# A change to a kernel

A Trainium2 kernel in raw Bass. Each change is traced through the code before it is run; then its result is given, and at the end why.

## The inputs

From the reference program:

~~~python
kernel_name = 'mk_macaron_d1_jaxref_r8_a2d548'
~~~

The reference program's inputs, by name, type and shape:

~~~text
L0_attn_x: float32 [16, 256, 128]
L0_attn_ln_w: float32 [128]
L0_attn_ln_b: float32 [128]
L0_attn_wq: float32 [16, 128, 8]
L0_attn_wk: float32 [16, 128, 8]
L0_attn_wv: float32 [16, 128, 8]
L0_attn_wo: float32 [128, 128]
L0_ffn_ln1_weight: float32 [128]
L0_ffn_ln1_bias: float32 [128]
L0_ffn_ln2_weight: float32 [128]
L0_ffn_ln2_bias: float32 [128]
L0_ffn_qkv_weight: float32 [256, 128]
L0_ffn_proj_weight: float32 [128, 128]
L0_ffn_router_weight: float32 [128, 8]
L0_ffn_moe_w1: float32 [8, 128, 512]
L0_ffn_moe_w2: float32 [8, 512, 128]
~~~

## The kernel

This version passes the check below. Parts that the changes do not touch are left out, as marked.

~~~python
from contextlib import ExitStack
import numpy as np
import concourse.bass as bass
from concourse import mybir
F32 = mybir.dt.float32
BF16 = mybir.dt.bfloat16
U32 = mybir.dt.uint32
I32 = mybir.dt.int32
ALU = mybir.AluOpType
ACT = mybir.ActivationFunctionType
AX = mybir.AxisListType
P = 128
EPS = 1e-5
HEADS, HD = 16, 8
# ... lines 15 to 17 left out
def done(n):
    return n + (1 + CREDIT)
class Chain:
    def __init__(self, engine, sem):
        self.engine, self.sem, self.n = engine, sem, 0
# ... lines 23 to 40 left out
def macaron_kernel(nc, x, at_ln_w, at_ln_b, wq, wk, wv, wo, ln1_w, ln1_b, ln2_w, ln2_b,
                   qkv_w, proj_w, router_w, moe_w1, moe_w2, out, stages=3):
    S, B, D = x.shape
    NT = S * B // P
    HALVES = B // P
# ... lines 46 to 58 left out
    q_parts = nc.dram_tensor("q_parts", [S, 3, D, B], BF16).ap()
    k_parts = nc.dram_tensor("k_parts", [S, 3, D, B], BF16).ap()
    zero_rows = nc.dram_tensor("zero_rows", [3, HEADS * B], BF16).ap()
    ctx = ExitStack()
    with ctx:
# ... lines 64 to 73 left out
        banks = [ctx.enter_context(nc.psum_tensor(f"bank{i}", [P, 512], F32)) for i in range(2)]
        st_ps = [ctx.enter_context(nc.psum_tensor(f"pair{i}", [P, 2, 512], F32)) for i in range(2)]
        banks += [ctx.enter_context(nc.psum_tensor(f"bank{i}", [P, 512], F32)) for i in (2, 3)]
# ... lines 77 to 79 left out
        kT = sb("kT", [P, S, B])
        V = sb("V", [P, NT, D])
        prodQ = [sb(f"prodQ{i}", [P, S, B]) for i in range(2)]
        prodV = [sb(f"prodV{i}", [P, S, D]) for i in range(2)]
# ... lines 84 to 90 left out
        before = sb("before", [P, P])
# ... lines 92 to 110 left out
        with nc.Block() as block:
            N_LOADS = 16
            @block.sync
            def _(sp):
                sp.dma_start(X[:, :, :], xv).then_inc(loads, 16)
                sp.dma_start(prodV[0][:, 0:2, :], qkv_w.rearrange("(a p) f -> p a f", p=P)).then_inc(loads, 16)
# ... lines 117 to 135 left out
            def _(pool):
# ... lines 137 to 161 left out
                pool.affine_select(out=sel, in_=sel, compare_op=ALU.is_ge, fill=0.0,
                                   base=0, pattern=[[-HD, HEADS]], channel_multiplier=1).then_inc(consts, 1)
                pool.wait_ge(consts, 3)
                pool.affine_select(out=sel, in_=sel, compare_op=ALU.is_ge, fill=0.0,
                                   base=HD - 1, pattern=[[HD, HEADS]], channel_multiplier=-1).then_inc(consts, 1)
# ... lines 167 to 180 left out
            def _(dve):
                dve.wait_ge(wt_ps, 1)
                src = banks[0][:, 0:2 * P].rearrange("f (g c) -> f g c", c=4 * HD)
# ... lines 184 to 245 left out
        def ffn_half(half, last):
            L = f"f{half}"
            def sm(name):
                return sem(f"{L}_{name}")
            queue = queues[half]
            G = NT // 4
# ... lines 252 to 255 left out
            pqk, pv = st_ps, [banks[2], banks[3]]
            with nc.Block() as block:
                @block.sync
                def _(sp):
                    for c in credited:
                        sp.sem_inc(c, CREDIT)
                @block.vector
                def _(dve):
                    def normalise(n, u):
                        dve.wait_ge(zT_ps, done(n - 2))
                        for k in range(4):
                            j = n * 4 + k
                            ins = dve.tensor_scalar(stageZ[u][:, k, :], X[:, bass.ds(j, 1), :],
                                                    mean[:, bass.ds(j, 1)], r01[:, bass.ds(j, 1)],
                                                    ALU.subtract, ALU.mult)
                        ins.then_inc(z_ready, 1)
                        for k in range(4):
                            j = n * 4 + k
                            dve.tensor_scalar(H2[:, bass.ds(j, 1), :], X[:, bass.ds(j, 1), :],
                                              mean[:, bass.ds(j, 1)], r0[:, bass.ds(j, 1)],
                                              ALU.subtract, ALU.mult)
                    def keep_k(n, u):
                        dve.wait_ge(qk_ps, done(n))
                        dve.tensor_copy(kT[:, bass.ds(n * 2, 2), :],
                                        pqk[u][:, 1, :].rearrange("p (s b) -> p s b", s=2)).then_inc(k_copied, 1)
# ... lines 281 to 283 left out
                def _(pe):
                    def turn(n, u):
# ... lines 286 to 290 left out
                    def project(n, u):
                        pe.wait_ge(zT_ready, done(n))
                        pe.wait_ge(q_copied, done(n - 2))
                        pe.wait_ge(k_copied, done(n - 2))
                        pe.matmul(pqk[u][:, 0, :], WqT[:, :], stageT[u][:, :], start=True, stop=True)
                        pe.matmul(pqk[u][:, 1, :], WkT[:, :], stageT[u][:, :], start=True, stop=True).then_inc(qk_ps, 1)
                        pe.wait_ge(v_copied, done(n - 2))
                        for k in range(4):
                            ins = pe.matmul(pv[u][:, k * P:(k + 1) * P], stageT[u][:, k * P:(k + 1) * P],
                                            WvT[:, :], start=True, stop=True)
                        ins.then_inc(v_ps, 1)
                    ahead_of(pe, G, turn, project)
                @block.scalar
                def _(act):
# ... lines 305 to 309 left out
                    def keep_qv(n, u):
                        act.wait_ge(qk_ps, done(n))
                        act.activation(qT[:, bass.ds(n * 2, 2), :],
                                       pqk[u][:, 0, :].rearrange("p (s b) -> p s b", s=2), ACT.Copy).then_inc(q_copied, 1)
# ... lines 314 to 319 left out
            first = {s: groups.index((s, 0)) for s in range(S)}
# ... lines 321 to 339 left out
            with nc.Block() as block:
                @block.vector
                def _(dve):
                    chain = Chain(dve, own)
                    def qk_product(s):
                        n = 2 * (s // 2 + 1)
                        if s >= 2:
                            dve.wait_ge(red_ps, first[s - 2] + n_groups[s - 2])
                        dve.tensor_tensor(prodQ[s % 2][:, 0:n, :], bcast(qT[:, s, :], 1, n), kT[:, 0:n, :],
                                          ALU.mult).then_inc(prod_ready, 1)
                    def centre(s):
                        n = s + 1
                        dve.wait_ge(sc_ready, first[s] + n_groups[s])
                        chain(dve.tensor_reduce(mx[:, :, :], sc[s % 4][:, :, 0:n, :].rearrange("p a t h -> p a h t"),
                                                AX.X, ALU.max))
                        dve.tensor_tensor(sc[s % 4][:, :, 0:n, :], sc[s % 4][:, :, 0:n, :], bcast(mx[:, :, :], 2, n),
                                          ALU.subtract).then_inc(centred, 1)
                    def normalise(s):
                        n = s + 1
                        dve.wait_ge(exped, s + 1)
                        chain(dve.tensor_reduce(den[:, :, :], sc[s % 4][:, :, 0:n, :].rearrange("p a t h -> p a h t"),
                                                AX.X, ALU.add))
                        chain(dve.reciprocal(den[:, :, :], den[:, :, :]))
                        dve.tensor_tensor(sc[s % 4][:, :, 0:n, :], sc[s % 4][:, :, 0:n, :], bcast(den[:, :, :], 2, n),
                                          ALU.mult).then_inc(probs_ready, 1)
# ... lines 365 to 373 left out
                    def add(s):
                        dve.wait_ge(y_ps, s + 1)
                        h = H2[:, 2 * s:2 * s + 2, :]
                        dve.tensor_tensor(h, h, pY[:, 0:B].rearrange("p (a f) -> p a f", a=HALVES),
                                          ALU.add).then_inc(added, 1)
# ... lines 379 to 392 left out
                    def choose(m):
# ... lines 394 to 411 left out
                        dve.tensor_tensor(tiny[3][:, a:b], tops[1], tops[0], ALU.subtract).then_inc(gap, 1)
# ... lines 413 to 458 left out
                def _(pe):
# ... lines 460 to 471 left out
                    def to_columns(s):
                        for g in range(n_groups[s]):
                            n = first[s] + g
# ... lines 475 to 482 left out
                    def sum_pv(s, a):
# ... lines 484 to 486 left out
                        for t in range(s + 1):
                            ins = pe.matmul(pO[:, a * P:(a + 1) * P], prodV[a][:, t, :], ident[:, :],
                                            start=(t == 0), stop=(t == s))
                        ins.then_inc(pv_used, 1)
                    def project(s):
                        pe.wait_ge(o_sb, s + 1)
                        if s:
                            pe.wait_ge(added, s)
                        for a in range(HALVES):
                            ins = pe.matmul(pY[:, a * P:(a + 1) * P], attnT[s % 2][:, a * P:(a + 1) * P],
                                            WpT[:, :], start=True, stop=True)
                        ins.then_inc(y_ps, 1)
# ... lines 499 to 525 left out
                    for i in range(LAGS):
# ... lines 527 to 534 left out
                        if 0 <= i - 4 < S:
                            project(i - 4)
# ... lines 537 to 542 left out
                def _(pool):
                    pool.wait_ge(filled, 16 * 3)
                    for m in range(BATCHES):
                        for k in range(2):
                            pool.wait_ge(placed, 2 * m + k + 1)
                            for j in range(BT * m, BT * (m + 1)):
                                pool.indirect_dma_start(
                                    queue, bass.IndirectOffsetOnAxis(ap=put_at[k][:, j:j + 1], axis=0),
# ... lines 551 to 554 left out
                def _(act):
                    for i in range(LAGS):
                        if i < S:
                            for g in range(n_groups[i]):
                                n, m = first[i] + g, 32 * units(i, g)
# ... lines 560 to 569 left out
                        if i < S:
                            for g in range(n_groups[i]):
                                n, m = first[i] + g, units(i, g)
# ... lines 573 to 575 left out
                                for par in range(2):
                                    src = banks[2 + n % 2][:, 2 * par * P:2 * (par + 1) * P]
                                    src = src.rearrange("p (a j h) -> p a j h", a=HALVES, h=32)[:, :, 0:m, 0:HEADS]
                                    t0 = 8 * g + par
                                    ins = act.activation(sc[i % 4][:, :, t0:t0 + 2 * m - 1:2, :], src, ACT.Copy)
                                ins.then_inc(sc_ready, 1)
                        if 0 <= i - 3 < S:
# ... lines 583 to 586 left out
                            act.activation(attnT[s % 2][:, :], pO[:, 0:B], ACT.Copy).then_inc(o_sb, 1)
# ... lines 588 to 600 left out
            w_in = [sm(f"w_in{u}") for u in range(2)]
            xe_in = [sm(f"xe_in{u}") for u in range(2)]
            ye_out = [sm(f"ye_out{u}") for u in range(2)]
            counted, choice_own = sm("counted"), sm("choice_own")
            xeT_ps, xeT_ready, h_ps, h_ready, y2_ps, y2_copied, ye_free, at_ready = credited = [sm(n) for n in (
                "xeT_ps", "xeT_ready", "h_ps", "h_ready", "y2_ps", "y2_copied", "ye_free", "at_ready")]
            px, py = [banks[0], banks[1]], [banks[2], banks[3]]
            with nc.Block() as block:
                @block.sync
                def _(sp):
                    for c in credited:
                        sp.sem_inc(c, CREDIT)
                    with sp.Fori(0, NPAIR) as i:
                        for u in range(2):
                            sp.wait_ge(y2_ps, done(i * NC2 + (u * NCH - NCH - 1)))
                            sp.dma_start(w1s[u], moe_w1[bass.ds(i * 2 + u, 1), :, :].rearrange("e p f -> p (e f)"))\
                              .then_inc(w_in[u], 16)
                            sp.dma_start(w2s[u], moe_w2[bass.ds(i * 2 + u, 1), :, :]
                                         .rearrange("e (c p) f -> p (e c) f", p=P)).then_inc(w_in[u], 16)
                            for c in range(NCH):
# ... lines 621 to 624 left out
                                sp.dma_start(xe[q % 2], queue[bass.ds(n * CH, CH), :]
                                             .rearrange("(a p) f -> p a f", p=P)).then_inc(xe_in[q % 2], 16)
                @block.tensor
                def _(pe):
                    def turn(i, q):
# ... lines 630 to 657 left out
                    turn(0, 0)
                    up(0, 0)
                    turn(0, 1)
                    with pe.Fori(0, NPAIR - 1) as i:
                        for q in range(NC2):
                            up(i, q + 1)
                            turn(i, q + 2)
                            down(i, q)
                    for q in range(NC2):
                        if q + 1 < NC2:
                            up(NPAIR - 1, q + 1)
                        if q + 2 < NC2:
                            turn(NPAIR - 1, q + 2)
                        down(NPAIR - 1, q)
                @block.scalar
                def _(act):
                    with act.Fori(0, NPAIR) as i:
# ... lines 675 to 682 left out
                def _(dve):
                    def scale(i, q):
# ... lines 685 to 687 left out
                        dve.tensor_scalar(xeT[b], px[b][:, 0:CH], lnp[:, 2:3], lnp[:, 3:4],
                                          ALU.mult, ALU.add).then_inc(xeT_ready, 1)
                        i, q = i + q // NC2, q % NC2
                        dve.wait_ge(ye_free, done(n - NCH))
                        dve.tensor_scalar(choice[b][:, :], xe[b][:, :, FIRST],
                                          rank_of[:, bass.ds(i * 2 + q // NCH, 1)], float(N),
                                          ALU.not_equal, ALU.mult).then_inc(choice_own, 1)
                        dve.wait_ge(choice_own, n + 1)
                        dve.tensor_tensor(answer_at[q % NCH][:, :], choice[b][:, :], xe[b][:, :, TOKEN], ALU.add)\
# ... lines 697 to 704 left out
                    with dve.Fori(0, NPAIR - 1) as i:
# ... lines 706 to 713 left out
                def _(pool):
                    with pool.Fori(0, NPAIR) as i:
                        for q in range(NC2):
                            n = i * NC2 + q
                            pool.wait_ge(y2_copied, done(n))
                            pool.sem_inc(counted, 1)
                            for a in range(2):
                                pool.indirect_dma_start(
                                    answers, bass.IndirectOffsetOnAxis(ap=answer_at[q % NCH][:, a:a + 1], axis=0),
                                    ye[q % 2][:, a * D:(a + 1) * D], None, bounds_check=2 * N - 1, oob_is_err=False)\
                                    .then_inc(ye_out[q % 2], 16)
                            if q:
                                pool.wait_ge(ye_out[(q - 1) % 2], i * (32 * NCH) + 32 * ((q - 1) // 2 + 1))
                                pool.sem_inc(ye_free, 1)
                        pool.wait_ge(ye_out[(NC2 - 1) % 2], i * (32 * NCH) + 32 * NCH)
                        pool.sem_inc(ye_free, 1)
            PIECE = 4
            got = [sm(f"got{k}") for k in range(NT // PIECE)]
            mixed, own2, stored = sm("mixed"), sm("own2"), sm("stored")
            rows = [m[:, :, :].rearrange("p s (a f) -> p (s a) f", f=D) for m in (qT, kT)]
            by_choice = answers.rearrange("(k n p) f -> k p n f", k=2, p=P)
            with nc.Block() as block:
                @block.vector
                def _(dve):
                    chain = Chain(dve, own2)
                    for j in range(NT):
                        dve.wait_ge(got[j // PIECE], 32)
                        for k in range(2):
                            chain(dve.scalar_tensor_tensor(H2[:, j, :], rows[k][:, j, :], gate[k][:, j:j + 1],
                                                           H2[:, j, :], ALU.mult, ALU.add))
                        dve.scalar_tensor_tensor(X[:, j, :], H2[:, j, :], 0.5, X[:, j, :], ALU.mult, ALU.add)\
# ... lines 745 to 752 left out
                def _(sp):
# ... lines 754 to 756 left out
                    if last:
# ... lines 758 to 761 left out
        PART_Q, PART_K = (0, 0, 1, 1, 0, 2), (0, 1, 0, 1, 2, 0)
        MROW = 64
        KB = B // P
        flat = "p s b -> p (s b)"
        stack_space = [prodQ[0][:, :, :], prodQ[1][:, :, :], H2[:, :, :].rearrange("p n f -> p (n f)")
                       .rearrange("p (s b) -> p s b", s=S)]
        qs, ks = ([m.rearrange(flat)[:, w * 2048:(w + 1) * 2048].bitcast(BF16)
                   .rearrange("p (h t) -> p h t", h=HEADS) for m in stack_space] for w in range(2))
        PT = [prodV[i // 2][:, :, :].rearrange(flat)[:, (i % 2) * 1024:(i % 2 + 1) * 1024]
              .rearrange("p (j c) -> p j c", j=2) for i in range(4)]
        Vp = [qT[:, 4 * i:4 * i + 4, :].rearrange(flat).rearrange("p (a h c) -> p a h c", a=KB, c=32)
# ... lines 773 to 779 stand in the diff
        mx3 = kT[:, 5, 0:3 * HEADS].rearrange("p (h c) -> p h c", c=3)
        negm = kT[:, 6, 0:KB * HEADS].rearrange("p (a h) -> p a h", a=KB)
        rec = kT[:, 7, 0:KB * 4].rearrange("p (a j) -> p a j", a=KB)
        m_rest = [kT[0:HEADS, 8 + i, :] for i in range(2)]
        m_parts = kT[0:HEADS, 10:12, :].rearrange(flat).bitcast(BF16)[:, 0:3 * B].rearrange("p (c t) -> p c t", c=3)
        def attention_half():
# ... lines 786 to 791 stand in the diff
                    "z_ready", "zT_ps", "zT_ready", "qk_ps", "hi_ready", "rest_ready", "mid_ready", "lo_ready",
                    "v_ps", "v_copied", "parts_out")]
            coef, q_out, k_out, counted_groups = sm("coef"), sm("q_out"), sm("k_out"), sm("counted_groups")
            ln_own = sm("ln_own")
            pz = [banks[0], banks[1]]
            pqk, pv = st_ps, [banks[2], banks[3]]
            with nc.Block() as block:
                @block.sync
# ... lines 800 to 817 stand in the diff
                    dve.tensor_scalar(grow[:, :], r0[:, :], 1.0, None, ALU.add)
                    dve.tensor_tensor(shift[:, :], mean[:, :], r0[:, :], ALU.mult).then_inc(coef, 1)
                    dve.wait_ge(coef, 1)
                    def normalise(n, u):
                        dve.wait_ge(zT_ps, done(n - 2))
                        for k in range(4):
                            j = n * 4 + k
                            ins = dve.tensor_scalar(stageZ[u][:, k, :], X[:, bass.ds(j, 1), :],
                                                    mean[:, bass.ds(j, 1)], r01[:, bass.ds(j, 1)],
                                                    ALU.subtract, ALU.mult)
                        ins.then_inc(z_ready, 1)
                        for k in range(4):
                            j = n * 4 + k
                            dve.tensor_scalar(X[:, bass.ds(j, 1), :], X[:, bass.ds(j, 1), :],
                                              grow[:, bass.ds(j, 1)], shift[:, bass.ds(j, 1)],
# ... lines 833 to 858 stand in the diff
                        pe.wait_ge(z_ready, done(n))
                        pe.wait_ge(zT_ready, done(n - 2))
                        for k in range(4):
                            ins = pe.transpose(pz[u][:, k * P:(k + 1) * P], stageZ[u][:, k, :], ident[:, :])
                        ins.then_inc(zT_ps, 1)
                    def project(n, u):
                        pe.wait_ge(zT_ready, done(n))
                        pe.wait_ge(rest_ready, done(n - 2))
                        pe.matmul(pqk[u][:, 0, :], Wqa[:, :], stageT[u][:, :], start=True, stop=True)
                        pe.matmul(pqk[u][:, 1, :], Wka[:, :], stageT[u][:, :], start=True, stop=True).then_inc(qk_ps, 1)
                        pe.wait_ge(v_copied, done(n - 2))
                        for k in range(4):
                            ins = pe.matmul(pv[u][:, k * P:(k + 1) * P], stageT[u][:, k * P:(k + 1) * P],
                                            Wva[:, :], start=True, stop=True)
                        ins.then_inc(v_ps, 1)
                    ahead_of(pe, G, turn, project)
                @block.scalar
                def _(act):
# ... lines 877 to 881 left out
                    def high_parts(n, u):
                        act.wait_ge(qk_ps, done(n))
                        act.wait_ge(parts_out, done(n - 2))
                        for w in range(2):
                            ins = act.activation(parts[w][u][:, 0, :], pqk[u][:, w, :], ACT.Copy)
                        ins.then_inc(hi_ready, 1)
                        act.wait_ge(v_ps, done(n))
                        act.activation(V[:, bass.ds(n * 4, 4), :],
                                       pv[u][:, :].rearrange("p (k f) -> p k f", k=4), ACT.Copy)\
# ... lines 891 to 920 stand in the diff
                sequence(At(0, 0), True, False)
                with engine.Fori(0, (S - 4) // 3) as i:
                    for c in range(1, 4):
                        sequence(At(i, c), False, False)
                for b in range(S - 3, S):
                    sequence(At(0, b), False, b == S - 1)
            with nc.Block() as block:
                @block.sync
# ... lines 929 to 942 stand in the diff
                            sp.dma_start(qs[at.v][MROW + c:MROW + c + 1, :, :], m_parts[:, c:c + 1, :])\
                              .then_inc(m_in[at.v], 16)
# ... lines 945 to 973 stand in the diff
                    def spread_v(at):
                        wait_count(pv_done, done((at.b - 2) * PAIRS - 1))
                        for a in range(KB):
                            ins = pool.tensor_copy(Vp[at.v][:, a, :, 0:HD],
                                                   V[:, bass.ds(at.b * KB + a, 1), :]
                                                   .rearrange("p a (h d) -> p (a h) d", d=HD))
                        ins.then_inc(vp_ready, 1)
                    def sequence(at, first, last):
                        for pr in range(PAIRS):
                            wait_count(exp_done, done(at.b * PAIRS + pr))
# ... lines 984 to 987 left out
                            if pr == 3 and not last:
                                spread_v(at.next())
                    spread_v(At(0, 0))
                    all_sequences(pool, sequence)
                @block.tensor
                def _(pe):
                    def scores(at, h):
                        n = at.b * HEADS + h
                        ps, q, k = s_bank[h % 2], qs[at.v][:, h, :], ks[at.v][:, h, :]
                        if h == 0:
                            pe.wait_ge(stack_in[at.v], (at.turn + 1) * PERB)
                        pe.wait_ge(s_max, done(n - 2))
                        pe.matmul(ps[:, 0:2 * P], identb[:, :], causal[:, :], start=True, stop=False,
                                  skip_group_check=True)
                        pe.matmul(ps[:, 0:P], q[:, 0:P], k[:, 0:P], start=False, stop=False, skip_group_check=True)
                        pe.matmul(ps[:, P:2 * P], q[:, P:2 * P], k[:, P:2 * P], start=False, stop=False,
                                  skip_group_check=True)
                        pe.matmul(ps[:, 2 * P:3 * P], q[:, P:2 * P], k[:, 0:P], start=False, stop=True,
                                  skip_group_check=True).then_inc(s_ps, 1)
# ... lines 1007 to 1012 left out
                    def scores_t(at, pr):
                        n = at.b * PAIRS + pr
                        if pr == 0:
                            pe.wait_ge(m_in[at.v], at.turn * 48 + 48)
                        pe.wait_ge(exp_done, done(n - 2))
                        for j in range(2):
                            h = 2 * pr + j
                            ps, q, k = st_ps[pr % 2][:, j, :], qs[at.v][:, h, :], ks[at.v][:, h, :]
                            pe.matmul(ps[:, 0:B], k[:, 0:P], q, start=True, stop=True)
                            ins = pe.matmul(ps[:, B:B + P], k[:, P:2 * P], q[:, P:2 * P], start=True, stop=True)
                        ins.then_inc(st_done, 1)
                    def weighted_sum(at, pr):
                        n = at.b * PAIRS + pr
                        pe.wait_ge(masked, done(n))
                        if pr == 0:
                            pe.wait_ge(vp_ready, done(at.b))
                        if pr % 2 == 0:
                            pe.wait_ge(sums_copied, done(at.b * 4 + (pr // 2 - 1)))
                        for j in range(2):
                            h = 2 * pr + j
                            o = pv_bank[32 * (h % 4):32 * (h % 4) + 32, 0:B]
                            pe.matmul(o, Vp[at.v][:, 0, h, :], PT[pr % 4][:, j, 0:B], start=True, stop=False)
                            ins = pe.matmul(o[:, P:B], Vp[at.v][:, 1, h, :], PT[pr % 4][:, j, B:B + P],
                                            start=False, stop=True)
                        ins.then_inc(pv_done, 1)
# ... lines 1038 to 1044 left out
                    def turn_heads(at, skipped=0):
                        pe.wait_ge(heads_done, done(at.b * 4 + 3))
                        pe.wait_ge(shared_free, done(use(at.b + 1, TURN) - 1 - skipped))
# ... lines 1048 to 1050 left out
                    def project(at, skipped=0):
                        pe.wait_ge(outT_ready, done(at.b))
                        pe.wait_ge(shared_free, done(use(at.b + 1, OUT) - 1 - skipped))
                        for a in range(KB):
                            ins = pe.matmul(shared[:, a * P:(a + 1) * P], heads_outT[:, a * P:(a + 1) * P],
                                            Woa[:, :], start=True, stop=True)
                        ins.then_inc(shared_ps, 1)
                    def sequence(at, first, last):
                        before_, next_ = at.next(-1), at.next()
                        for pr in range(PAIRS):
                            todo = maxima_at(at, pr)
# ... lines 1062 to 1073 stand in the diff
                                if pr == 2:
# ... lines 1075 to 1089 stand in the diff
                        scores(At(0, 1), h)
                    maxima_rows(0, 0)
                    all_sequences(pe, sequence)
                    at = At(0, S - 1)
                    weighted_sum(at, PAIRS - 2)
                    sums_to_tokens(at, 2, 1)
# ... lines 1096 to 1102 stand in the diff
                        act.wait_ge(pv_done, done(at.b * PAIRS + (2 * g + 1)))
                        act.wait_ge(shared_ps, done(sum_use(at.b, g - 2) - skipped if g >= 2
                                                 else sum_use(at.b - 1, g + 2)))
                        act.activation(sums[g % 2], pv_bank[:, 0:B], ACT.Copy).then_inc(sums_copied, 1)
                    def copy_heads(at, skipped=0):
                        act.wait_ge(shared_ps, done(use(at.b + 1, TURN) - skipped))
                        act.activation(heads_outT, shared[:, 0:B], ACT.Copy).then_inc(shared_free, 1)
                        act.wait_ge(shared_free, done(use(at.b + 1, TURN) - skipped))
                        act.sem_inc(outT_ready, 1)
                    def sequence(at, first, last):
                        for pr in range(PAIRS):
                            n = at.b * PAIRS + pr
# ... lines 1115 to 1118 left out
                            if pr == 1 and not first:
                                copy_sums(at.next(-1), 3)
                            if pr == 3 and not first:
                                copy_heads(at.next(-1))
                            if pr in (3, 5, 7):
                                copy_sums(at, (pr - 3) // 2, last)
                    all_sequences(act, sequence)
                    copy_sums(At(0, S - 1), 3, 1)
                    copy_heads(At(0, S - 1), 1)
                @block.vector
                def _(dve):
                    def maxima(b, h):
                        n = b * HEADS + h
                        if h == 0:
                            dve.wait_ge(m_ready, done(b - 1))
                        dve.wait_ge(s_ps, done(n))
                        dve.tensor_reduce(mx3[:, h, :], s_bank[h % 2][:, 0:3 * P].rearrange("p (c t) -> p c t", c=3),
                                          AX.X, ALU.max, negate=True).then_inc(s_max, 1)
# ... lines 1137 to 1140 left out
                    def split_maxima(at, n):
                        dve.wait_ge(shared_ps, done(n))
                        src = shared[0:HEADS, 0:B]
                        if at.c:
                            last_ = at.next(-1)
                            dve.wait_ge(m_in[last_.v], last_.turn * 48 + 48)
                        own = at.b * 2
                        dve.tensor_copy(m_parts[:, 0, :], src).then_inc(dve_own, 1)
                        dve.wait_ge(dve_own, done(own))
                        dve.tensor_tensor(m_rest[0], src, m_parts[:, 0, :], ALU.subtract).then_inc(shared_free, 1)
                        dve.wait_ge(shared_free, done(n))
                        dve.tensor_copy(m_parts[:, 1, :], m_rest[0]).then_inc(dve_own, 1)
                        dve.wait_ge(dve_own, done(own + 1))
                        dve.tensor_tensor(m_parts[:, 2, :], m_rest[0], m_parts[:, 1, :], ALU.subtract)\
                           .then_inc(mp_ready, 1)
                    def normalise(at, g, skipped=0):
                        dve.wait_ge(shared_ps, done(sum_use(at.b, g) - skipped))
                        src = shared[:, 0:B].rearrange("p (a j c) -> p a j c", a=KB, c=32)
                        dve.reciprocal(rec, src[:, :, :, HD]).then_inc(rec_ready, 1)
                        dve.wait_ge(rec_ready, done(at.b * 4 + g))
                        out_ = heads_out[at.v][:, :, 32 * g:32 * g + 32].rearrange("p a (j d) -> p a j d", d=HD)
                        dve.tensor_tensor(out_, src[:, :, :, 0:HD], bcast(rec, 3, HD), ALU.mult)\
                           .then_inc(heads_done, 1)
                        dve.wait_ge(heads_done, done(at.b * 4 + g))
                        dve.sem_inc(shared_free, 1)
                    def add(at, skipped=0):
                        dve.wait_ge(shared_ps, done(use(at.b + 1, OUT) - skipped))
                        xb = X[:, bass.ds(at.b * KB, KB), :]
                        dve.tensor_tensor(xb, xb, shared[:, 0:B].rearrange("p (a f) -> p a f", a=KB), ALU.add)\
                           .then_inc(shared_free, 1)
# ... lines 1171 to 1193 stand in the diff
                    for h in range(HEADS // 2):
                        maxima(1, h)
                    split_maxima(At(0, 0), 0)
                    all_sequences(dve, sequence)
# ... lines 1198 to 1204 stand in the diff
                    @block.sync
                    def _(sp):
                        sp.dma_start(outv, X[:, :, :]).then_inc(stored, 16)
                        sp.wait_ge(stored, 16)
        ffn_half(0, stages == 1)
        if stages >= 2:
            recycle_semaphores()
# ... lines 1212 to 1219 left out
def kernel(**inputs):
# ... lines 1221 to 1230 left out
    for i, (shape, dtype) in enumerate(_OUTS):
# ... lines 1232 to 1237 left out
~~~

## The check

Each version is built for the chip and then run in the instruction-level simulator with its race detector on. The run must end, and the outputs must be finite and agree with the reference within bounds. A version can fail by a data race, a semaphore race, a deadlock, NaN or inf, wrong values, a read of memory that it has not written, or a refusal by the build. The simulator fills memory that was never written with NaN and refuses most reads of bytes that still belong to an earlier tile.

## Change 1, to the kernel above

~~~diff
--- before.py
+++ after.py
@@ -773,7 +773,7 @@
               for i in range(3)]
         parts = [[kT[:, 3 * (2 * w + i):3 * (2 * w + i) + 3, :].rearrange(flat).bitcast(BF16)
                   .rearrange("p (c n) -> p c n", c=3) for i in range(2)] for w in range(2)]
-        rest = [kT[:, 12 + 2 * w:14 + 2 * w, :].rearrange(flat) for w in range(2)]
+        rest = [[m[:, 4 * w:4 * w + 4, :].rearrange(flat) for m in prodV] for w in range(2)]
         sums = [kT[:, i, :] for i in range(2)]
         heads_out = [kT[:, i, :].rearrange("p (a f) -> p a f", a=KB) for i in (2, 3, 13)]
         heads_outT = kT[:, 4, :]
@@ -786,6 +786,23 @@
             def sm(name):
                 return sem(f"at_{name}")
             grow, shift = tiny[0], tiny[1]
+            class At:
+                def __init__(self, i, c):
+                    self.i, self.c = i, c
+                    self.b, self.v, self.turn = i * 3 + c, c % 3, i + c // 3
+                def next(self, k=1):
+                    return At(self.i, self.c + k)
+            PERB = 13 * 16
+            cleared = sm("cleared")
+            stack_in = [sm(f"stack_in{u}") for u in range(3)]
+            def load(sp, at):
+                for r in range(6):
+                    for stack, src, p_ in ((qs, q_parts, PART_Q), (ks, k_parts, PART_K)):
+                        sp.dma_start(stack[at.v][HD * r:HD * (r + 1), :, :],
+                                     src[bass.ds(at.b, 1), p_[r], :, :]
+                                     .rearrange("a (h d) t -> d (a h) t", d=HD)).then_inc(stack_in[at.v], 16)
+                sp.dma_start(qs[at.v][MROW:MROW + 3, :, :].rearrange("p h t -> p (h t)"), zero_rows)\
+                  .then_inc(stack_in[at.v], 16)
             G = NT // 4
             z_ready, zT_ps, zT_ready, qk_ps, hi_ready, rest_ready, mid_ready, lo_ready, v_ps, v_copied, \
                 parts_out = credited = [sm(n) for n in (
@@ -800,18 +817,25 @@
                 def _(sp):
                     for c in credited:
                         sp.sem_inc(c, CREDIT)
-                    with sp.Fori(0, G // 2) as i:
+                    def send(i, u):
+                        n = i * 2 + u
+                        sp.wait_ge(lo_ready, done(n))
+                        for w, (dst, s_) in enumerate(((q_parts, q_out), (k_parts, k_out))):
+                            for b in range(2):
+                                sp.dma_start(dst[bass.ds(i * 4 + (2 * u + b), 1), :, :, :]
+                                             .rearrange("a c f t -> f (a c) t"),
+                                             parts[w][u][:, :, b * B:(b + 1) * B]).then_inc(s_, 16)
+                        sp.wait_ge(q_out, n * 32 + 32)
+                        sp.wait_ge(k_out, n * 32 + 32)
+                        sp.sem_inc(parts_out, 1)
+                    send(0, 0)
+                    sp.wait_ge(cleared, 2)
+                    load(sp, At(0, 0))
+                    load(sp, At(0, 1))
+                    send(0, 1)
+                    with sp.Fori(1, G // 2) as i:
                         for u in range(2):
-                            n = i * 2 + u
-                            sp.wait_ge(lo_ready, done(n))
-                            for w, (dst, s_) in enumerate(((q_parts, q_out), (k_parts, k_out))):
-                                for b in range(2):
-                                    sp.dma_start(dst[bass.ds(i * 4 + (2 * u + b), 1), :, :, :]
-                                                 .rearrange("a c f t -> f (a c) t"),
-                                                 parts[w][u][:, :, b * B:(b + 1) * B]).then_inc(s_, 16)
-                            sp.wait_ge(q_out, n * 32 + 32)
-                            sp.wait_ge(k_out, n * 32 + 32)
-                            sp.sem_inc(parts_out, 1)
+                            send(i, u)
                 @block.vector
                 def _(dve):
                     input_norm(dve, ln_own)
@@ -833,26 +857,45 @@
                                               ALU.mult, ALU.subtract)
                     def leave_rest(n, u):
                         dve.wait_ge(hi_ready, done(n))
-                        dve.wait_ge(lo_ready, done(n - 1))
+                        dve.wait_ge(lo_ready, done(n - 2))
                         for w in range(2):
-                            ins = dve.tensor_tensor(rest[w], pqk[u][:, w, :], parts[w][u][:, 0, :], ALU.subtract)
+                            ins = dve.tensor_tensor(rest[w][u], pqk[u][:, w, :], parts[w][u][:, 0, :], ALU.subtract)
                         ins.then_inc(rest_ready, 1)
                     ahead_of(dve, G, normalise, leave_rest)
                 @block.gpsimd
                 def _(pool):
+                    for m in stack_space[0:2]:
+                        pool.memset(m, 0.0)
+                    pool.drain().then_inc(cleared, 1)
+                    pool.wait_ge(cleared, 1)
+                    for k_ in ks[0:2]:
+                        ins = pool.memset(k_[MROW:MROW + 3, :, :], 1.0)
+                    ins.then_inc(cleared, 1)
+                    pool.wait_ge(cleared, 2)
                     with pool.Fori(0, G // 2) as i:
                         for u in range(2):
                             n = i * 2 + u
                             pool.wait_ge(rest_ready, done(n))
                             pool.sem_inc(counted_groups, 1)
                             for w in range(2):
-                                ins = pool.tensor_copy(parts[w][u][:, 1, :], rest[w])
+                                ins = pool.tensor_copy(parts[w][u][:, 1, :], rest[w][u])
                             ins.then_inc(mid_ready, 1)
                             pool.wait_ge(mid_ready, done(n))
                             for w in range(2):
-                                ins = pool.tensor_tensor(parts[w][u][:, 2, :], rest[w], parts[w][u][:, 1, :],
+                                ins = pool.tensor_tensor(parts[w][u][:, 2, :], rest[w][u], parts[w][u][:, 1, :],
                                                          ALU.subtract)
                             ins.then_inc(lo_ready, 1)
+                    pool.memset(stack_space[2], 0.0)
+                    for v in Vp:
+                        pool.memset(v, 0.0)
+                    pool.drain().then_inc(cleared, 1)
+                    pool.wait_ge(cleared, 3)
+                    pool.memset(ks[2][MROW:MROW + 3, :, :], 1.0).then_inc(cleared, 1)
+                    pool.wait_ge(cleared, 4)
+                    for v in Vp:
+                        ins = pool.memset(v[:, :, :, HD:HD + 1], 1.0)
+                    ins.then_inc(cleared, 1)
+                    pool.wait_ge(cleared, 5)
                 @block.tensor
                 def _(pe):
                     def turn(n, u):
@@ -891,30 +934,24 @@
                            .then_inc(v_copied, 1)
                     ahead_of(act, G, scale, high_parts)
             PAIRS = HEADS // 2
-            PERB = 13 * 16
             LAG = 2
             def maxima_at(at, pr):
                 of, h = (at.next(), HEADS // 2 + 2 * pr) if pr < PAIRS // 2 else (at.next(2), 2 * pr - HEADS // 2)
                 return [(of, h), (of, h + 1)] if exists(of) else []
-            cleared, counted = sm("cleared"), sm("counted")
-            stack_in = [sm(f"stack_in{u}") for u in range(3)]
+            counted = sm("counted")
             m_in = [sm(f"m_in{u}") for u in range(3)]
             s_ps, s_max, m_ready, mp_ready, st_done, exp_done, masked, pv_done, sums_copied, vp_ready, \
                 shared_ps, shared_free, heads_done, outT_ready, rec_ready, dve_own = credited = [sm(n) for n in (
                     "s_ps", "s_max", "m_ready", "mp_ready", "st_done", "exp_done", "masked", "pv_done",
                     "sums_copied", "vp_ready", "shared_ps", "shared_free", "heads_done", "outT_ready", "rec_ready", "dve_own")]
             s_bank, pv_bank, shared = [banks[0], banks[1]], banks[2], banks[3]
-            SUM2, SUM3, TURN, OUT, MAXIMA, SUM0, SUM1 = range(7)
+            SUM2, SUM3, TURN, MAXIMA, OUT, SUM0, SUM1 = range(7)
             def use(b, k):
+                if k == MAXIMA and isinstance(b, int) and b == 0:
+                    return 1
                 return b * 7 + (k - 3)
             def sum_use(b, g):
                 return use(b, SUM0 + g) if g < 2 else use(b + 1, SUM2 + g - 2)
-            class At:
-                def __init__(self, i, c):
-                    self.i, self.c = i, c
-                    self.b, self.v, self.turn = i * 3 + c, c % 3, i + c // 3
-                def next(self, k=1):
-                    return At(self.i, self.c + k)
             def exists(at):
                 return not isinstance(at.b, int) or at.b < S
             def all_sequences(engine, sequence):
@@ -929,14 +966,6 @@
                 def _(sp):
                     for c in credited:
                         sp.sem_inc(c, CREDIT)
-                    def load(at):
-                        for r in range(6):
-                            for stack, src, p_ in ((qs, q_parts, PART_Q), (ks, k_parts, PART_K)):
-                                sp.dma_start(stack[at.v][HD * r:HD * (r + 1), :, :],
-                                             src[bass.ds(at.b, 1), p_[r], :, :]
-                                             .rearrange("a (h d) t -> d (a h) t", d=HD)).then_inc(stack_in[at.v], 16)
-                        sp.dma_start(qs[at.v][MROW:MROW + 3, :, :].rearrange("p h t -> p (h t)"), zero_rows)\
-                          .then_inc(stack_in[at.v], 16)
                     def send_maxima(at):
                         sp.wait_ge(mp_ready, done(at.b))
                         for c in range(3):
@@ -945,29 +974,13 @@
                     def sequence(at, first, last):
                         if exists(at.next(2)):
                             sp.wait_ge(st_done, done(at.b * PAIRS - 1))
-                            load(at.next(2))
+                            load(sp, at.next(2))
                         if not last:
                             send_maxima(at.next())
-                    sp.wait_ge(cleared, 1)
-                    load(At(0, 0))
-                    load(At(0, 1))
                     send_maxima(At(0, 0))
                     all_sequences(sp, sequence)
                 @block.gpsimd
                 def _(pool):
-                    for m in stack_space:
-                        pool.memset(m, 0.0)
-                    for v in Vp:
-                        pool.memset(v, 0.0)
-                    pool.drain().then_inc(cleared, 1)
-                    pool.wait_ge(cleared, 1)
-                    for v in Vp:
-                        ins = pool.memset(v[:, :, :, HD:HD + 1], 1.0)
-                    ins.then_inc(cleared, 1)
-                    pool.wait_ge(cleared, 2)
-                    for n, k_ in enumerate(ks):
-                        pool.memset(k_[MROW:MROW + 3, :, :], 1.0).then_inc(cleared, 1)
-                        pool.wait_ge(cleared, 3 + n)
                     def wait_count(s_, value):
                         pool.wait_ge(s_, value)
                         pool.sem_inc(counted, 1)
@@ -1062,12 +1075,6 @@
                             if todo:
                                 scores(*todo.pop(0))
                             scores_t(at, pr)
-                            if pr >= LAG:
-                                weighted_sum(at, pr - LAG)
-                            elif not first:
-                                weighted_sum(before_, PAIRS + pr - LAG)
-                            if todo:
-                                scores(*todo.pop(0))
                             if not first:
                                 if pr == 0:
                                     sums_to_tokens(before_, 2)
@@ -1075,15 +1082,20 @@
                                     sums_to_tokens(before_, 3)
                                 if pr == 3:
                                     turn_heads(before_)
-                                if pr == 4:
-                                    project(before_)
                             if pr == 4 and not last:
                                 maxima_rows(next_.b, use(at.b, MAXIMA))
-                            if pr == 5:
+                            if pr == 5 and not first:
+                                project(before_, last)
+                            if pr == 6:
                                 sums_to_tokens(at, 0, last)
-                            if pr == 6:
+                            if pr == 7:
                                 sums_to_tokens(at, 1, last)
-                    pe.wait_ge(cleared, 5)
+                            if pr >= LAG:
+                                weighted_sum(at, pr - LAG)
+                            elif not first:
+                                weighted_sum(before_, PAIRS + pr - LAG)
+                            if todo:
+                                scores(*todo.pop(0))
                     for h in range(HEADS):
                         scores(At(0, 0), h)
                     for h in range(HEADS // 2):
@@ -1096,7 +1108,7 @@
                     weighted_sum(at, PAIRS - 1)
                     sums_to_tokens(at, 3, 1)
                     turn_heads(at, 1)
-                    project(at, 1)
+                    project(at, 2)
                 @block.scalar
                 def _(act):
                     def copy_sums(at, g, skipped=0):
@@ -1171,23 +1183,26 @@
                     def sequence(at, first, last):
                         before_, next_ = at.next(-1), at.next()
                         for pr in range(PAIRS):
-                            for of, h in maxima_at(at, pr):
-                                maxima(of.b, h)
+                            todo = maxima_at(at, pr)
+                            if todo:
+                                maxima(todo[0][0].b, todo[0][1])
                             if not first:
                                 if pr == 0:
                                     normalise(before_, 2)
                                 if pr == 2:
                                     normalise(before_, 3)
-                                if pr == 4:
-                                    add(before_)
+                            if pr == 4 and not last:
+                                split_maxima(next_, use(at.b, MAXIMA))
+                            if pr == 5 and not first:
+                                add(before_, last)
+                            if pr == 6:
+                                normalise(at, 0, last)
+                            if pr == 7:
+                                normalise(at, 1, last)
+                            if todo:
+                                maxima(todo[1][0].b, todo[1][1])
                             if pr == 3 and not last:
                                 combine(next_.b)
-                            if pr == 4 and not last:
-                                split_maxima(next_, use(at.b, MAXIMA))
-                            if pr == 5:
-                                normalise(at, 0, last)
-                            if pr == 6:
-                                normalise(at, 1, last)
                     for h in range(HEADS):
                         maxima(0, h)
                     combine(0)
@@ -1198,7 +1213,7 @@
                     at = At(0, S - 1)
                     normalise(at, 2, 1)
                     normalise(at, 3, 1)
-                    add(at, 1)
+                    add(at, 2)
             if stages == 2:
                 stored = sm("stored")
                 with nc.Block() as block:
~~~

### Trace

1. Hunks in order.
 - `rest` moves from kT slices 12 to 15 to `prodV[u][:, 4w:4w+4]`, one buffer per w and u.
 - `At`, `PERB`, `cleared`, `stack_in` and `load` move ahead of the normalisation block.
 - sync: the loop body becomes `send`; trip 0 is peeled around `load` of batches 0 and 1.
 - vector: `leave_rest` waits `lo_ready` at n-2.
 - gpsimd: the clears of prodQ, H2 and Vp move into this block.
 - Order of uses of `shared` (banks[3]): MAXIMA now precedes OUT, with `use` special at b=0.
 - The second block loses the sync loads, the gpsimd clears and the tensor wait `cleared, 5`.
 - tensor and vector bodies are reordered; the tail calls take `project(at, 2)` and `add(at, 2)`.

2. Sizes: `w * 2048` for two halves of `s b` and H2 viewed with the same shape give S*B = 4096. With that, B = 2P gives S = 16, B = 256, NT = 32, G = 8. `rest[w][u]` is 4*128 = 512 fp32, matching `pqk[u][:, w, :]`. w=0 takes 0..511 and w=1 takes 512..1023, so all four are disjoint. PT shares prodV but is first used in the next block. Where stageZ and stageT live is left out.

3. Is the double-buffered rest ordered? leave_rest(2) writes rest[w][0] after `lo_ready` reaches done(0). That increment is on the gpsimd `tensor_tensor` that reads the w=1 buffer last. The w=0 reads precede it in the same engine, on the same partitions, so each core has finished its share. n=0 and n=1 pass on credit. gpsimd reads after `rest_ready` done(n). PSUM reuse is held by `rest_ready` done(n-2) in project. No gap.

4. parts: act writes part 0 after `parts_out` done(n-2). Parts 1 and 2 follow through hi_ready, then rest_ready. The DMA out of u=0 at n=0 is complete before `sem_inc(parts_out, 1)`. That chain is intact.

5. Does the early load read rows that have landed? send(0,0) writes `dst` rows 0 and 1 with two DMAs per stream; the wait is 0*32+32 = 32 on each of q_out and k_out. Full counts mean landed data, as the DMA page of the Trainium skill requires before a dependent DMA is issued. load reads rows 0 and 1 only. send(0,1) then writes rows 2 and 3, wait 64. The loop runs i = 1, 2, 3, last n = 7, rows 14 and 15, wait 256. Count and coverage match the former loop.

6. The loads write prodQ[0] and prodQ[1]. gpsimd zeroes both, `drain` raises cleared to 1, then ones go to partitions 64..66 of ks[0] and ks[1], cleared 2. sync waits 2. The later increments 3, 4, 5 do not replace what wait 2 needs, because gpsimd issues them in sequence. The GPSIMD page warns that cores are not mutually ordered; the wait after the drain separates zero from one. The two one-memsets are disjoint and on the same core.

7. Could anything else in the normalisation block touch prodQ? Besides the clears and the loads, printed lines write stageZ, X, parts, rest, V, grow and shift in SBUF. `input_norm` and the homes of stageZ and stageT are left out, so a conflict cannot be shown. zero_rows is written in left-out lines; attention code is placed after `ffn_half(0, ...)`, so only the unseen writer matters.

8. Late clears: H2 is zeroed after gpsimd passes the last rest. This block's printed normalise writes X, not H2. Vp lies in qT, also untouched. Drain gives 3, ones on ks[2] give 4, the Vp ones give 5, and gpsimd waits 5 before leaving the block. The second block's load of batch 2 into H2 starts after the block end. Removing `pe.wait_ge(cleared, 5)` therefore loses nothing: q and k come through `stack_in`, Vp through `vp_ready`.

9. stack_in: 12 part DMAs and one zero row give 13*16 = 208 = PERB. Batches 0, 1, 2 use v = 0, 1, 2 at turn 0. Batch 3 is loaded in at=1 after st_done done(7), all eight pairs of batch 0, and its PE wait is 2*208. Loads in flight across the block end are covered by the same wait in `scores`.

10. Deadlock in block one? send(0,0) needs lo_ready done(0), which gpsimd reaches after clears that depend on nothing. sync's cleared wait is already met. n=2 needs parts_out from send(0,0), n=3 from send(0,1); both arrive.

11. Numbering of `shared`. Start: maxima 0. b=0: MAXIMA returns 1 by the special case, SUM0 = 5-3 = 2, SUM1 = 3. b=1: SUM2 4, SUM3 5, TURN 6, MAXIMA 7, OUT 8, SUM0 9, SUM1 10. b=2 starts at 11. b=14 ends at 101. b=15: SUM2 102, SUM3 103, TURN 104, no MAXIMA, OUT 106-1 = 105, SUM0 107-1 = 106, SUM1 107. `project(before_, last)` and `add(before_, last)` pass that 1. Tail: SUM2 109-1 = 108, SUM3 109, TURN 110, OUT 113-2 = 111. Every index is used once.

12. Issue order on tensor: pr 0 SUM2, 2 SUM3, 3 TURN, 4 MAXIMA, 5 OUT, 6 SUM0, 7 SUM1. vector: 0, 2, split at 4, add at 5, normalise at 6 and 7; scalar frees TURN at 3. The orders agree.

13. Can the reordered PE body block? Pair 1 is summed at pr 3, and scalar copies g=0 at pr 3. Before that scalar runs copy_heads, needing TURN, which PE issues before weighted_sum(1); TURN needs heads_done from vector's pr 2. weighted_sum(2) at pr 4 needs sums_copied g=0. g=1 needs pair 3, summed at pr 5, consumed at pr 7. copy g=2 needs pair 5, summed at pr 7, and SUM0's shared_ps from pr 6. g=3 needs pair 7, summed at the next pr 1, plus SUM1. All precede their users.

14. Is combine early? At pr 3 todo holds heads 14 and 15 of next; vector runs both maxima before `combine`. PE issues score 15 at the end of pr 3, after weighted_sum(1), which waits masked pair 1 only. maxima_rows at pr 4 follows. At pr 4 vector does head 0, split, head 1; PE issues score 0, maxima rows, score 1. At pr 5 PE's project waits for split's shared_free, which vector reaches without score 1. That closes the cycle question.

15. At b=14 todo is empty from pr 4 and at b=15 throughout; both `if todo` guards cover it. heads_outT is overwritten only after the next TURN's shared_ps, and PE issued project earlier; the TensorE page says matmuls complete in program order.

16. Weighing: semaphore values, use numbers, peeled trips and buffers agree on every printed line. The riskiest new access is the early load into prodQ, closed by `sp.wait_ge(cleared, 2)` after the q_out and k_out waits. Remaining risk is scratch in unseen lines overlapping prodQ or prodV. The forecast is that the version passes.

Verdict before the run: it passes the check (chance of passing: 79 in 100).

### Result

The version passed the check.

## Why change 1 passed

A near version failed with a data race:

~~~text
RaceCondition: Serialization hazard (Pool instruction with Q7 core 0 writing SBUF partitions 64-79 then Pool instruction with Q7 core 4 writing SBUF partitions 64-79): the earlier instruction is Pool instruction #175 and engine Pool is only synchronized with Pool instructions through #173 when the current instruction issues; two Q7 cores both reading, or both writing, the same 16 SBUF partitions at the same time can corrupt data and hang the Pool engine (seen on trn2 hardware). Make the Pool engine wait for the earlier instruction's completion before it issues the current one.
Earlier instruction:
[cut]
~~~

From that version to this one:

~~~diff
--- before.py
+++ after.py
@@ -872,4 +872,5 @@
                         ins = pool.memset(k_[MROW:MROW + 3, :, :], 1.0)
                     ins.then_inc(cleared, 1)
+                    pool.wait_ge(cleared, 2)
                     with pool.Fori(0, G // 2) as i:
                         for u in range(2):
@@ -890,7 +891,10 @@
                     pool.drain().then_inc(cleared, 1)
                     pool.wait_ge(cleared, 3)
-                    pool.memset(ks[2][MROW:MROW + 3, :, :], 1.0)
+                    pool.memset(ks[2][MROW:MROW + 3, :, :], 1.0).then_inc(cleared, 1)
+                    pool.wait_ge(cleared, 4)
                     for v in Vp:
-                        pool.memset(v[:, :, :, HD:HD + 1], 1.0)
+                        ins = pool.memset(v[:, :, :, HD:HD + 1], 1.0)
+                    ins.then_inc(cleared, 1)
+                    pool.wait_ge(cleared, 5)
                 @block.tensor
                 def _(pe):
@@ -1105,5 +1109,5 @@
                     sums_to_tokens(at, 3, 1)
                     turn_heads(at, 1)
-                    project(at, 1)
+                    project(at, 2)
                 @block.scalar
                 def _(act):
@@ -1210,5 +1214,5 @@
                     normalise(at, 2, 1)
                     normalise(at, 3, 1)
-                    add(at, 1)
+                    add(at, 2)
             if stages == 2:
                 stored = sm("stored")
~~~

The weakest place is the moved Pool clears. The ones go in with `pool.memset(k_[MROW:MROW + 3, :, :], 1.0)`, which starts at partition 64, so Q7 core 0 serves partitions 64 to 79. A Pool instruction that starts at partition 0 serves them with core 4. Pool program order does not hold back core 4, so the later instruction needs a wait on the earlier one's completion.

The near version lacked that wait in two places: between the `ks[0:2]` ones and the `rest` copies of the loop, and between the `ks[2]` ones and `pool.memset(v[:, :, :, HD:HD + 1], 1.0)`. Its message fits the first place: core 0 then core 4 writing 64-79, with #175 unfinished and only #173 known complete, two `ks[0:2]` ones after the drain. It does not name the pair, but at the second place only one memset, the `ks[2]` ones, stands between the drain and the next Pool instruction, so the first is the likely one. The lines that cure the race are `pool.wait_ge(cleared, 2)` and, after the added increment, `pool.wait_ge(cleared, 4)`. The added `pool.wait_ge(cleared, 5)` then completes the Vp ones before the block ends.

The rule on core numbering comes from the message. That consecutive Pool instructions are no barrier between cores is stated in the Trainium skill's GPSIMD Engine Reference.

On a chip. No chip run of this version is shown, and a pass in the simulator leaves that open.

The trace in hindsight. The forecast was right. Steps 6 and 8 walk the deciding lines and count `cleared` correctly as 1, 2, 3, 4, 5. They use the waits to part zeros from ones and to end the block; they never ask whether the ones at start 64 and the next Pool instruction at start 0 put two cores on partitions 64-79. So the risk that broke the near version was closed by waits whose purpose went unstated. Steps 2 and 7 rested on left-out lines for stageZ, stageT, `input_norm` and the writer of `zero_rows`; the pass shows no conflict there in the simulator. The recount of `shared` uses in step 11, up to 111, holds.

To carry over. When Pool memsets that start at a partition other than 0 are moved or stripped of waits, map each neighbour's Q7 cores from its own start partition and require a completion wait wherever different cores meet on the same 16 partitions.
